# Mean of gathered item rows, fused with user state, projected to scores

A Trainium2 kernel in raw Bass, and a series of changes to it. Each change is traced through the code, then its result is given.

For each of four 128-row tiles, VectorE sorts the index keys, Pool gathers table rows into a ring of nine slots, and VectorE adds the masked rows into the PSUM buffer `total_ps`. A share of the last table row, weighted by `n_left`, and the gathers into `home` complete the sum, which leaves PSUM into `total`; the bytes of `total` first hold `bias_rows`. For tile 0, TensorE sums the slots from `DVE_FIRST` on through `kept` masks. ScalarE scales the turned sums to a mean, TensorE fuses it with the user part and projects it, first over seven resident chunks and then over nine rounds of chunk pairs, with operands split into high and low parts. Order between and within engines comes from explicit semaphore waits such as `added`, `last_added`, `home_added` and `packed`.

## The inputs

The reference program's inputs, by name, type and shape:

~~~text
r_user_rep: float32 [512, 512]
r_indices: int32 [512, 50]
L0_rec_item_embeddings: float32 [12500, 512]
L0_rec_W_fuse: float32 [1024, 512]
L0_rec_b_fuse: float32 [512]
L0_rec_W_proj: float32 [512, 12500]
L0_rec_b_proj: float32 [12500]
~~~

## The kernel

This version passes the check below. Parts that the changes do not touch are left out, as marked.

~~~python
from contextlib import ExitStack
import concourse.bass as bass
from concourse import mybir
P = 128
F32 = mybir.dt.float32
F32R = mybir.dt.float32r
I32 = mybir.dt.int32
ALU = mybir.AluOpType
ACT = mybir.ActivationFunctionType
AX_X = mybir.AxisListType.X
TILES = 4
HK = 4
CHUNK = 500
RESIDENT = 7
ROUNDS = 9
UNITS = 7
SLOTS = (11, 11, 17, 17)
LISTING = 2
LISTED = 7
SORTED = 24
RING = 9
USES = tuple(n + (t < LISTING) for t, n in enumerate(SLOTS))
START = tuple(sum(USES[:t]) for t in range(TILES))
HOME_AT = (2, 2, 2, 2)
LAPS_AT = (8, 8, 7, 7)
DVE_FIRST = 7
PE_FIRST = SLOTS[0] - DVE_FIRST
PE_LAST = 0
AHEAD = 5
TURN_EVERY = RESIDENT + 1
HOME_AFTER = (0, 7, 6, 6)
FAR = 1024.0
OUT_SLOTS = 3
BIAS_AT = (4, 5, 6, 7, 0, 2, 3)
LO_ROW = 32
GATE = 7
def retrieval_scores(nc, user_t_in, indices, table, w_fuse, b_fuse, last_item, w_proj, b_proj, out):
    H, B = user_t_in.shape
    K = indices.shape[1] // TILES
    V = table.shape[0]
    CHUNKS = V // CHUNK
    LAST = V - 1
    COLUMNS = SORTED + K
    assert B == TILES * P and H == HK * P and V % CHUNK == 0 and CHUNKS == RESIDENT + 2 * ROUNDS
    assert max(SLOTS) + 2 < SORTED < K and AHEAD + 2 * (RESIDENT - 1) == SLOTS[-1] and SLOTS[0] + 2 + LISTED <= SORTED
    user_dram = user_t_in.rearrange("(k p) n -> k p n", p=P)
    wf_dram = w_fuse.rearrange("(s k p) n -> s p k n", s=2, p=P)
    bp_dram = b_proj.rearrange("(a v) -> a v", a=1)
    out_dram = out.rearrange("(t p) v -> t p v", p=P)
    out_pairs = out.rearrange("(q s p) v -> s p q v", q=2, s=2, p=P)
    with ExitStack() as ctx:
        def sb(name, shape, dt=F32):
            return ctx.enter_context(nc.sbuf_tensor(name, shape, dt))
        def sem(name):
            return ctx.enter_context(nc.semaphore(name))
# ... lines 56 to 69 left out
        key_sorted = sb("key_sorted", [P, SORTED])
        mask = sb("mask", [P, TILES, SORTED])
        rows = sb("rows", [P, TILES, COLUMNS + 1], I32)
        lap_row = sb("lap_row", [P, TILES], I32)
# ... lines 74 to 77 left out
        laps_i = sb("laps_i", [1, TILES], I32)
        n_left = sb("n_left", [P, TILES])
        extras = sb("extras", [P, LISTING])
        too_many = sb("too_many", [P, LISTING])
# ... lines 82 to 89 left out
        with ExitStack() as first:
            def fb(name, shape, dt=F32):
                return first.enter_context(nc.sbuf_tensor(name, shape, dt))
# ... lines 93 to 96 left out
            total = fb("total", [P, H])
            last_rows = fb("last_rows", [P, H])
            wf_ret = fb("wf_ret", [P, HK, H])
            ret_t = fb("ret_t", [P, HK, P])
# ... lines 101 to 112 left out
        pairs_ps = [ctx.enter_context(nc.psum_tensor(f"pair{i}", [P, 2, 512], F32)) for i in range(4)]
# ... lines 114 to 127 left out
        fused_ps = banks[0:HK]
        total_ps = banks[4]
        wide_ps = banks[5:8]
        first_ps = wide_ps[2]
# ... lines 132 to 208 left out
        def raw_of(c):
            return c % 4
        def raw_uses(c):
            return c // 4 + 1
        def chunk_unit(of, c, k):
            if c == 0:
                return (w0_hi, w0_lo)[of][:, k:k + 2, :]
            return (w_hi, w_lo)[of][:, 2 * (c - 1) + k // 2, :, :]
        def chunk_rows(of, c, k):
            if c == 0:
                return (w0_hi, w0_lo)[of][:, k, :]
            return (w_hi, w_lo)[of][:, 2 * (c - 1) + k // 2, k % 2, :]
        def pair_chunk(i, j):
            return RESIDENT + 2 * i + j
        def pair_raw(i, j):
            return (3 - j) if i % 2 else (1 - j)
        def b_block(i, k, j):
            return raws[pair_raw(i, j)][:, 2 * k:2 * k + 2, :]
        def unit_place(i, u):
            return (2 * (RESIDENT - 1) + UNITS * (i % 2) + u) % (2 * UNITS)
        def unit(of, i, u):
            return (w_hi, w_lo)[of][:, unit_place(i, u), :, :]
        B11, T2, B21, T3, T1, T4, B22 = range(UNITS)
        LAST_GROUP = TILES * RESIDENT - 1
        def unit_source(i, u):
            return {B11: b_block(i, 0, 0), B21: b_block(i, 1, 0), B22: b_block(i, 1, 1), T3: b_block(i, 0, 1),
                    T1: t_sums[:, 0, :, :], T2: t_sums[:, 1, :, :], T4: t_sums[:, 1, :, :]}[u]
        def units_made(i, u):
            return UNITS * i + u + 1
        def pair_loads(i):
            return i // 2 + 1
        def static(t):
            return SLOTS[t] + 1
        def place(t, i):
            return (START[t] + i) % RING
        def slot_uses(t, i):
            return (START[t] + i) // RING + 1
        def last_add(t):
            return SLOTS[t] - 1 - PE_LAST if t == 1 else SLOTS[t] - 1
        def adds_done(t, i):
            return (DVE_FIRST if t else 0) + sum(last_add(u) + 1 for u in range(1, t)) + i + 1
        def turn_bank(t):
            return wide_ps[(TURN_EVERY * t - 1) % 3] if t else first_ps
        def group_bank(t, c):
            if group_of(t, c) == LAST_GROUP:
                return wide_ps[1]
            return wide_ps[(TURN_EVERY * t + c) % 3]
        def group_of(t, c):
            return RESIDENT * t + c
        def wait_copied(engine, g):
            engine.wait_ge(copied, g + 1)
        block = ctx.enter_context(nc.Block())
        @block.sync
        def _(sp):
            def load_chunk(c):
                for h in range(2):
                    if c >= 4:
                        sp.wait_ge(lo_ready, 2 * (c - 4) + h + 1)
                    sp.dma_start(raws[raw_of(c)][:, 2 * h:2 * h + 2, :], w_proj[c, :, 2 * h:2 * h + 2, :])\
                      .then_inc(w_landed[raw_of(c)][h], 16)
            def load_bias(c):
                sp.dma_start(bias[:, BIAS_AT[c]:BIAS_AT[c] + 1, 0:CHUNK],
                             bp_dram[:, c * CHUNK:(c + 1) * CHUNK].unsqueeze(1).to_broadcast([P, 1, CHUNK]))\
                  .then_inc(bias_landed[c], 16)
            def store(t, c):
                g = group_of(t, c)
                wait_copied(sp, g)
                sp.dma_start(out_dram[t, :, c * CHUNK:(c + 1) * CHUNK], out_sb[:, g % OUT_SLOTS, :])\
                  .then_inc(out_stored[g % OUT_SLOTS], 16)
            sp.dma_start(idx[:, 0:K], indices[:, 0:K]).then_inc(first_idx_landed, 16)
            for k in range(HK):
                sp.dma_start(wf_user[:, k, :], wf_dram[0, :, k, :]).then_inc(wf_user_landed[k], 16)
                if k == 0:
                    sp.dma_start(idx[:, K:TILES * K], indices[:, K:TILES * K]).then_inc(idx_landed, 16)
            sp.dma_start(last_rows[:], last_item.to_broadcast([P, H])).then_inc(last_landed, 16)
            load_chunk(0)
            sp.wait_ge(total_zeroed, 1)
# ... lines 286 to 305 left out
            def load_block(i, k, j):
                sp.dma_start(b_block(i, k, j), w_proj[pair_chunk(i, j), :, 2 * k:2 * k + 2, :])\
                  .then_inc(pair_landed[pair_raw(i, j)][k], 16)
            def load_pair(i):
                for j in range(2):
                    for k in range(2):
                        load_block(i, k, j)
            def load_pair_bias(i):
                for j in range(2):
                    c = pair_chunk(i, j)
                    sp.dma_start(pair_bias[i % 2][j].unsqueeze(1),
                                 bp_dram[:, c * CHUNK:(c + 1) * CHUNK].unsqueeze(1).to_broadcast([P, 1, CHUNK]))\
                      .then_inc(pair_bias_landed[i % 2][j], 16)
            def store_pair(i, n):
                e = 4 * i + n
                half, j = ((0, 0), (1, 1), (1, 0), (0, 1))[n]
                c = pair_chunk(i, j)
                sp.wait_ge(pair_evacuated, e + 1)
                sp.dma_start(out_pairs[half, :, :, c * CHUNK:(c + 1) * CHUNK], pair_out[e % OUT_SLOTS])\
                  .then_inc(pair_stored[e % OUT_SLOTS], 16)
# ... lines 326 to 348 left out
            for i in range(ROUNDS):
# ... lines 350 to 352 left out
                if i:
                    store_pair(i - 1, 2)
                    if i + 1 < ROUNDS and i > 0:
                        load_pair_bias(i + 1)
                    store_pair(i - 1, 3)
# ... lines 358 to 370 left out
        def _(pool):
# ... lines 372 to 379 left out
            def gather(to, column, **how):
                return nc.gpsimd.indirect_dma_start(
                    out=to, out_offset=None, in_=table,
                    in_offset=bass.IndirectOffsetOnAxis(ap=column, axis=0), **how)
            def place_free(t, i):
# ... lines 385 to 388 left out
                j = q - START[u]
                if u == 0 and j == SLOTS[0]:
                    pool.wait_ge(ret_turned, 1)
                elif u == 0 and j >= DVE_FIRST:
                    pool.wait_ge(slot_summed, j - DVE_FIRST + 1)
                elif j > last_add(u):
                    pool.wait_ge(late_summed, j - last_add(u))
                else:
                    pool.wait_ge(added, adds_done(u, j))
            def gather_home(t):
                if t:
                    pool.wait_ge(home_added, t)
                gather(home[:], rows[:, t, 0:1]).then_inc(home_landed[t], 16)
# ... lines 402 to 411 left out
            for t in range(TILES):
                for i in range(USES[t]):
                    if t == 0 and (i == 0 or (i + 1) % 8 == 0):
                        pool.wait_ge(rows_ready, (i + 1) // 8 + 1)
                    elif i == 0:
                        pool.wait_ge(rows_ready, SORTED // 8 + t)
                    if i == HOME_AT[t]:
# ... lines 419 to 423 left out
                    place_free(t, i)
                    skip = {} if t == 0 and i < RING else {"bounds_check": LAST - 1, "oob_is_err": False}
                    gather(ring[:, place(t, i), :], list_row[:, t:t + 1] if i == SLOTS[t] else rows[:, t, i + 1:i + 2],
                           **skip).then_inc(slot_landed[place(t, i)], 16)
        @block.scalar
        def _(act):
            for k in range(HK):
                act.dma_start(user_t[:, k, :], user_dram[k]).then_inc(user_landed[k], 16)
            def split_hi(c, halves=(0, 1)):
                for h in halves:
                    act.wait_ge(w_landed[raw_of(c)][h], 16 * raw_uses(c))
                    nc.scalar.copy(chunk_unit(0, c, 2 * h), raws[raw_of(c)][:, 2 * h:2 * h + 2, :])\
                      .then_inc(hi_ready, 1)
            def keep(i):
                nc.scalar.activation(kept[i], ident[:], ACT.Copy, scale=mask[:, 0, DVE_FIRST + i + 1:DVE_FIRST + i + 2])\
                  .then_inc(kept_ready, 1)
            def mean(t):
                act.wait_ge(ret_turned, t + 1)
                if t:
                    act.wait_ge(fused, HK * t)
                for k in range(HK):
                    nc.scalar.mul(ret_t[:, k, :], turn_bank(t)[:, k * P:(k + 1) * P], 1.0 / K).then_inc(ret_ready, 1)
            def share_last(t):
                act.wait_ge(n_left_ready, 1)
                act.wait_ge(last_landed, 16)
                if t == 1:
                    act.wait_ge(home_added, 1)
                else:
                    act.wait_ge(added, adds_done(t - 1, last_add(t - 1)))
                nc.scalar.activation(total_ps[:], last_rows[:], ACT.Copy, scale=n_left[:, t:t + 1]).then_inc(last_added, 1)
            def fused_hi(t, parts=range(HK)):
                for n in parts:
                    act.wait_ge(fused, HK * t + n + 1)
                    nc.scalar.activation(f_hi[:, t, n, :], fused_ps[n][:, t * P:(t + 1) * P], ACT.Identity,
                                         bias=bf_col[:, n:n + 1]).then_inc(f_hi_ready, 1)
            def keep_last(j):
                act.wait_ge(mask_ready, 2)
                act.wait_ge(fused, HK)
                nc.scalar.activation(ret_t[:, j, :], ident[:], ACT.Copy,
                                     scale=mask[:, 1, last_add(1) + j + 2:last_add(1) + j + 3]).then_inc(kept_ready, 1)
            def copy_out(t, c):
                g = group_of(t, c)
                act.wait_ge(projected, g + 1)
                if g >= OUT_SLOTS:
                    act.wait_ge(out_stored[g % OUT_SLOTS], 16 * (g // OUT_SLOTS))
                nc.scalar.copy(out_sb[:, g % OUT_SLOTS, :], group_bank(t, c)[:, 0:CHUNK]).then_inc(copied, 1)
            def store_first(c):
                act.wait_ge(copied, c + 1)
                act.dma_start(out_dram[0, :, c * CHUNK:(c + 1) * CHUNK], out_sb[:, c % OUT_SLOTS, :])\
                  .then_inc(out_stored[c % OUT_SLOTS], 16)
            def seed(t, c):
                act.wait_ge(bias_landed[c], 16)
                if c == 2:
                    act.wait_ge(ret_ready, HK * (t + 1))
                elif group_of(t, c) == LAST_GROUP:
                    act.wait_ge(copied, LAST_GROUP - 1)
                else:
                    act.wait_ge(copied, group_of(t, c - 3) + 1 if c > 2 else group_of(t - 1, RESIDENT - 2 + c) + 1)
                nc.scalar.copy(group_bank(t, c)[:, 0:CHUNK], bias[:, BIAS_AT[c], 0:CHUNK]).then_inc(seeded, 1)
            act.wait_ge(ident_ready, 1)
            act.wait_ge(mask_ready, 1)
            for i in range(PE_FIRST):
                keep(i)
            nc.scalar.copy(bias_pick, ident[:, 0:RESIDENT]).then_inc(bias_hi_ready, 1)
            act.wait_ge(bias_hi_ready, 1)
            nc.scalar.copy(bias_pick[LO_ROW:LO_ROW + RESIDENT, :],
                           ident[LO_ROW:LO_ROW + RESIDENT, LO_ROW:LO_ROW + RESIDENT]).then_inc(bias_hi_ready, 1)
            act.wait_ge(bias_rows_landed, 32)
            nc.scalar.copy(bias_split, bias_rows).then_inc(bias_hi_ready, 1)
            act.wait_ge(packed, LISTING)
            split_hi(0)
            split_hi(1)
            share_last(1)
            mean(0)
            split_hi(2, (0,))
            act.wait_ge(bf_landed, 16)
            fused_hi(0)
            split_hi(2, (1,))
            split_hi(3)
            for c in range(RESIDENT):
                if c == RESIDENT - 1:
                    share_last(2)
                    mean(1)
                copy_out(0, c)
                if c < PE_LAST:
                    keep_last(c)
                store_first(c)
                if c == 2:
                    split_hi(5)
                elif c in (0, 1):
                    split_hi(4, (c,))
                elif c in (3, 4):
                    split_hi(6, (c - 3,))
            seed(1, 0)
# ... lines 518 to 526 left out
            seed(2, 0)
            share_last(3)
            mean(2)
            copy_out(1, RESIDENT - 1)
# ... lines 531 to 538 left out
            def s_hi_of(q):
                act.wait_ge(s_summed, q + 1)
                nc.scalar.copy(s_hi[:, q, :, :, :].rearrange("p a k n -> p (a k n)"),
                               s_sum[:, :, :].rearrange("p a n -> p (a n)")).then_inc(s_hi_ready, 1)
            def unit_hi_of(i, u):
                if u in (B11, B21):
                    act.wait_ge(pair_landed[pair_raw(i, 0)][u == B21], 16 * pair_loads(i))
                elif u == B22:
                    act.wait_ge(pair_landed[pair_raw(i, 1)][1], 16 * pair_loads(i))
                else:
                    act.wait_ge(t_summed, 4 * i + {T1: 1, T2: 2, T3: 3, T4: 4}[u])
                if i < 2:
                    if unit_place(i, u) < 2 * (RESIDENT - 1):
                        act.wait_ge(projected, group_of(TILES - 1, 1 + unit_place(i, u) // 2) + 1)
                elif u in (B21,):
                    act.wait_ge(c_done, i - 1)
                elif u in (T1, B22):
                    act.wait_ge(b_done, 2 * (i - 2) + (1 if u == T1 else 2))
                else:
                    act.wait_ge(a_done, 4 * (i - 2) + {B11: 1, T2: 2, T3: 3, T4: 4}[u])
                nc.scalar.copy(unit(0, i, u), unit_source(i, u)).then_inc(unit_hi, 1)
            def keep_sum(i, n):
                act.wait_ge(a_done, 4 * i + n + 1)
                if n == 1 and i:
                    act.wait_ge(pair_evacuated, 4 * (i - 1) + 4)
                elif n == 2:
                    act.wait_ge(pair_evacuated, 4 * i + 1)
                elif n == 0 and i:
                    act.wait_ge(pair_evacuated, 4 * (i - 1) + 2)
                nc.scalar.copy(kept_sums[n % 2], a_ps[i % 2][:, :, 0:CHUNK]).then_inc(sum_kept, 1)
            def seed_b(i):
                act.wait_ge(pair_bias_landed[i % 2][1], 16 * (i // 2 + 1))
                if i:
                    act.wait_ge(pair_evacuated, 4 * (i - 1) + 4)
                else:
                    act.wait_ge(f_ready, HK * TILES)
                nc.scalar.copy(b_ps[:, :, 0:CHUNK], pair_bias[i % 2][1].unsqueeze(1).to_broadcast([P, 2, CHUNK]))\
                  .then_inc(b_seeded, 1)
            def seed_c(i):
                act.wait_ge(pair_bias_landed[i % 2][0], 16 * (i // 2 + 1))
                if i:
                    act.wait_ge(pair_evacuated, 4 * (i - 1) + 1)
                else:
                    act.wait_ge(f_ready, HK * TILES)
                nc.scalar.copy(c_ps[:, :, 0:CHUNK], pair_bias[i % 2][0].unsqueeze(1).to_broadcast([P, 2, CHUNK]))\
                  .then_inc(c_seeded, 1)
# ... lines 585 to 642 left out
        def _(dve):
            steps = [0]
            def then(instruction):
                steps[0] += 1
                instruction.then_inc(dve_step, 1)
                dve.wait_ge(dve_step, steps[0])
            def keys(a, b):
                here, raw = key[:, a:b], idx[:, a:b]
                then(nc.vector.tensor_scalar(here, raw, 0.0, float(V), ALU.is_lt, ALU.mult))
                then(nc.vector.scalar_tensor_tensor(here, raw, float(LAST), here, ALU.min, ALU.add))
                then(nc.vector.tensor_scalar(here, here, 0.0, -1.0, ALU.max, ALU.mult))
            def number():
                dve.wait_ge(numbered, 1)
                then(nc.vector.tensor_copy(places, places_i))
                dve.wait_ge(numbered, 2)
                then(nc.vector.tensor_copy(listing[:, :, :, 1].rearrange("p t j -> p (t j)"),
                                           list_row[:, 0:1].to_broadcast([P, LISTING * LISTED])))
                nc.vector.tensor_scalar(ones[:], token, 0.0, None, ALU.is_gt).then_inc(places_ready, 1)
                nc.vector.tensor_scalar(later, places, token, None, ALU.is_gt).then_inc(places_ready, 1)
            def key_of(t):
                return key[:, t * K:(t + 1) * K] if t < LISTING else rows[:, t, SORTED:COLUMNS].bitcast(F32)
            def sort(t):
                src = key_of(t)
                for n in range(SORTED // 8):
                    top = key_sorted[:, 8 * n:8 * n + 8]
                    then(nc.vector.max(top, src))
                    if t == 0:
                        nc.vector.tensor_scalar(rows[:, t, 8 * n:8 * n + 8], top, -1.0, None, ALU.mult)\
                          .then_inc(rows_ready, 1)
                    rest = key_left[:, n % 2, :]
                    then(nc.vector.match_replace(out=rest, in_to_replace=top, in_values=src, imm_value=-float(LAST)))
                    src = rest
                if t:
                    nc.vector.tensor_scalar(rows[:, t, 0:SORTED], key_sorted[:], -1.0, None, ALU.mult)\
                      .then_inc(rows_ready, 1)
                nc.vector.tensor_scalar(mask[:, t, :], key_sorted[:], -float(LAST), None, ALU.is_gt)\
                  .then_inc(mask_ready, 1)
                nc.vector.tensor_scalar(lap_row[:, t:t + 1], key_sorted[:, static(t):static(t) + 1], -1.0, None, ALU.mult)\
                  .then_inc(lap_row_set[t], 1)
                if t < LISTING:
                    then(nc.vector.tensor_scalar(listing[:, t, :, 0], key_sorted[:, static(t) + 1:static(t) + 1 + LISTED],
                                                 float(LAST), None, ALU.add))
                nc.vector.tensor_scalar(rows[:, t, SORTED:COLUMNS], src, -1.0, None, ALU.mult)\
                  .then_inc(rest_ready, 1)
                dve.wait_ge(mask_ready, t + 1)
                dve.wait_ge(rows_ready, SORTED // 8 + t)
                dve.wait_ge(rest_ready, t + 1)
            def count():
                then(nc.vector.tensor_scalar(flags, key[:], -float(LAST), None, ALU.is_gt))
                then(nc.vector.tensor_reduce(n_inner[:], flags.rearrange("p (t k) -> p t k", k=K), AX_X, ALU.add))
                nc.vector.tensor_scalar(extras[:], n_inner[:, 0:LISTING], -float(static(0) + 1), 0.0, ALU.add, ALU.max)\
                  .then_inc(counted, 1)
                then(nc.vector.tensor_copy(rows[:, LISTING:TILES, SORTED:COLUMNS].bitcast(F32),
                                           key[:, LISTING * K:TILES * K].rearrange("p (t k) -> p t k", k=K)))
            def count_columns():
                first, rest = most[:, 0:LISTING], most[:, LISTING:TILES]
                base = static(TILES - 1) + 1
                dve.wait_ge(counts_moved, 1)
                then(nc.vector.tensor_reduce(most[:], first_ps[:, :].rearrange("a (t p) -> a t p", p=P), AX_X, ALU.max))
                nc.vector.tensor_scalar(over[:, 0, LISTING:TILES], rest, base + 0.5, float(SORTED - base),
                                        ALU.is_gt, ALU.mult)
                then(nc.vector.tensor_scalar(over[:, 0, 0:LISTING], first, static(0) + 1 + LISTED + 0.5, None, ALU.is_gt))
                nc.vector.tensor_scalar(over[:, 1, LISTING:TILES], rest, SORTED + 0.5, float(K), ALU.is_gt, ALU.mult)
                then(nc.vector.scalar_tensor_tensor(too_many[:], offset_ps[:, LISTING:2 * LISTING], P + 0.5,
                                                    over[:, 0, 0:LISTING], ALU.is_gt, ALU.max))
                nc.vector.scalar_tensor_tensor(offset[:], too_many[:], FAR, offset_ps[:, 0:LISTING], ALU.mult, ALU.add)
                nc.vector.tensor_scalar(first, too_many[:], float(COLUMNS - static(0) - 1), float(static(0) + 1),
                                        ALU.mult, ALU.add)
                then(nc.vector.scalar_tensor_tensor(rest, over[:, 0, LISTING:TILES], float(base),
                                                    over[:, 1, LISTING:TILES], ALU.add, ALU.add))
                nc.vector.tensor_scalar(laps_i[:, 0:LISTING], most[0:1, 0:LISTING], float(SLOTS[0]), None, ALU.subtract)\
                  .then_inc(laps_ready, 1)
                nc.vector.tensor_scalar(laps_i[:, LISTING:TILES], most[0:1, LISTING:TILES], float(SLOTS[-1]), None,
                                        ALU.subtract).then_inc(laps_ready, 1)
            def count_left():
                then(nc.vector.tensor_tensor(taken[:, 1, :], n_inner[:], most[:], ALU.min))
                then(nc.vector.tensor_scalar(taken[:, 0, :], n_inner[:], 1.0, None, ALU.max))
                for a, b in ((0, LISTING), (LISTING, TILES)):
                    m = nc.vector.scalar_tensor_tensor(taken[:, 1, a:b], taken[:, 1, a:b], float(static(a)),
                                                       taken[:, 0, a:b], ALU.max, ALU.subtract)
                then(m)
                nc.vector.scalar_tensor_tensor(n_left[:], taken[:, 1, :], float(K), most[:], ALU.add, ALU.subtract)\
                  .then_inc(n_left_ready, 1)
                dve.wait_ge(n_left_ready, 1)
                dve.wait_ge(last_landed, 16)
            def list_spots(t):
                then(nc.vector.scalar_tensor_tensor(spot[:, t, :], places[:, 0:LISTED], offset[:, t:t + 1],
                                                    mask[:, t, static(t) + 1:static(t) + 1 + LISTED], ALU.add, ALU.mult))
                nc.vector.tensor_tensor(spots[:, t, :, :], places.unsqueeze(1).to_broadcast([P, LISTED, P]),
                                        spot[:, t, :].unsqueeze(2).to_broadcast([P, LISTED, P]), ALU.is_equal)\
                  .then_inc(spots_ready, 1)
            def list_rows(t):
                dve.wait_ge(packed, t + 1)
                nc.vector.tensor_scalar(list_row[:, t:t + 1], list_ps[:, 2 * t:2 * t + 1], -1.0, float(LAST),
                                        ALU.mult, ALU.add).then_inc(listed, 1)
                then(nc.vector.tensor_copy(list_token[:, t:t + 1], list_ps[:, 2 * t + 1:2 * t + 2]))
            def list_taken(t):
                if t:
                    dve.wait_ge(fused, HK)
                nc.vector.tensor_scalar(ret_t[:, PE_LAST, :] if t else kept[PE_FIRST], places, list_token[:, t:t + 1],
                                        None, ALU.is_equal).then_inc(list_kept, 1)
            def add(t, i):
                here = ring[:, place(t, i), :]
                dve.wait_ge(slot_landed[place(t, i)], 16 * slot_uses(t, i))
                if t == 0 and i == 0:
                    nc.vector.tensor_scalar(total_ps[:], here, mask[:, 0, 1:2], None, ALU.mult).then_inc(added, 1)
                    return
                if i == 0:
                    dve.wait_ge(last_added, t + 1)
                elif t and i == HOME_AFTER[t] + 1:
                    dve.wait_ge(home_added, t + 1)
                else:
                    dve.wait_ge(added, adds_done(t, i - 1))
                if i == last_add(t):
                    dve.wait_ge(ret_turned, t)
                nc.vector.scalar_tensor_tensor(total[:] if i == last_add(t) else total_ps[:], here,
                                               mask[:, t, i + 1:i + 2], total_ps[:], ALU.mult, ALU.add).then_inc(added, 1)
            def add_last():
                dve.wait_ge(added, adds_done(0, DVE_FIRST - 1))
                nc.vector.scalar_tensor_tensor(total_ps[:], last_rows[:], n_left[:, 0:1], total_ps[:], ALU.mult, ALU.add)\
                  .then_inc(last_added, 1)
            def add_home(t):
                if t == 0:
                    dve.wait_ge(padded, 1)
                laps = dve.value_load(laps_i[0:1, t:t + 1], min_val=2, max_val=COLUMNS - SLOTS[t])
                if t == 0:
                    dve.wait_ge(last_added, 1)
                else:
                    dve.wait_ge(added, adds_done(t, HOME_AFTER[t]))
                with dve.Fori(1, laps) as lap:
                    dve.wait_ge(home_landed[t], lap * 16 + 16)
                    nc.vector.tensor_copy(lap_row[:, t:t + 1], rows[:, t, bass.ds(lap + static(t), 1)])\
                      .then_inc(lap_row_set[t], 1)
                dve.wait_ge(home_landed[t], laps * 16)
                nc.vector.tensor_tensor(total_ps[:] if t else total[:], total_ps[:], home[:], ALU.add).then_inc(home_added, 1)
            def split_lo(c, halves=(0, 1)):
                for h in halves:
                    dve.wait_ge(hi_ready, 2 * c + h + 1)
                    raw, hi, lo = raws[raw_of(c)], chunk_unit(0, c, 2 * h), chunk_unit(1, c, 2 * h)
                    for k in range(2):
                        m = nc.vector.tensor_tensor(lo[:, k, :], raw[:, 2 * h + k, :], hi[:, k, :].bitcast(F32),
                                                    ALU.subtract)
                    m.then_inc(lo_ready, 1)
            def bias_lo():
                dve.wait_ge(bias_hi_ready, 3)
                nc.vector.tensor_tensor(bias_split[LO_ROW:LO_ROW + RESIDENT, :], bias_rows[LO_ROW:LO_ROW + RESIDENT, :],
                                        bias_split[LO_ROW:LO_ROW + RESIDENT, :].bitcast(F32), ALU.subtract)\
                  .then_inc(bias_lo_ready, 1)
            def fused_lo(t, parts=range(HK)):
                for n in parts:
                    dve.wait_ge(f_hi_ready, HK * t + n + 1)
                    nc.vector.scalar_tensor_tensor(f_lo[:, t, n, :], fused_ps[n][:, t * P:(t + 1) * P],
                                                   bf_col[:, n:n + 1], f_hi[:, t, n, :].bitcast(F32),
                                                   ALU.add, ALU.subtract).then_inc(f_ready, 1)
            def add_pair(t, i):
                add(t, i)
                add(t, i + 1)
            def f_of(a, k):
                return f_sum[:, a, 2 * k * P:2 * (k + 1) * P]
# ... lines 802 to 809 left out
            def s_start(q):
                if q:
                    dve.wait_ge(s_lo_ready, q)
                dve.wait_ge(f_summed, q + 1)
                nc.vector.tensor_tensor(s_sum[:, 0, :], f_of(1, 0), f_of(1, 1), ALU.add).then_inc(s_step, 1)
                nc.vector.tensor_tensor(s_sum[:, 2, :], f_of(0, 0), f_of(1, 0), ALU.subtract)
            def s_next(q):
                dve.wait_ge(s_step, 2 * q + 1)
                nc.vector.tensor_tensor(s_sum[:, 1, :], s_sum[:, 0, :], f_of(0, 0), ALU.subtract).then_inc(s_step, 1)
            def s_end(q):
                dve.wait_ge(s_step, 2 * q + 2)
                nc.vector.tensor_tensor(s_sum[:, 3, :], f_of(0, 1), s_sum[:, 1, :], ALU.subtract).then_inc(s_summed, 1)
            def s_lo_of(q):
                dve.wait_ge(s_hi_ready, q + 1)
                nc.vector.tensor_tensor(s_lo[:, q, :, :, :].rearrange("p a k n -> p (a k n)"),
                                        s_sum[:, :, :].rearrange("p a n -> p (a n)"),
                                        s_hi[:, q, :, :, :].rearrange("p a k n -> p (a k n)").bitcast(F32),
                                        ALU.subtract).then_inc(s_lo_ready, 1)
            def t_sum(i, n):
                here, there = [t_sums[:, x, :, :] for x in range(2)]
                if n == 1:
                    dve.wait_ge(pair_landed[pair_raw(i, 0)][0], 16 * pair_loads(i))
                    dve.wait_ge(pair_landed[pair_raw(i, 1)][0], 16 * pair_loads(i))
                    if i:
                        dve.wait_ge(unit_lo, units_made(i - 1, T1))
                    m = nc.vector.tensor_tensor(here, b_block(i, 0, 1), b_block(i, 0, 0), ALU.subtract)
                elif n == 2:
                    dve.wait_ge(pair_landed[pair_raw(i, 1)][1], 16 * pair_loads(i))
                    dve.wait_ge(t_summed, 4 * i + 1)
                    if i:
                        dve.wait_ge(unit_lo, units_made(i - 1, T4))
                    m = nc.vector.tensor_tensor(there, b_block(i, 1, 1), here, ALU.subtract)
                elif n == 3:
                    m = nc.vector.tensor_tensor(b_block(i, 0, 1), b_block(i, 1, 1), b_block(i, 0, 1), ALU.subtract)
                else:
                    dve.wait_ge(pair_landed[pair_raw(i, 0)][1], 16 * pair_loads(i))
                    dve.wait_ge(unit_lo, units_made(i, T2))
                    m = nc.vector.tensor_tensor(there, b_block(i, 1, 0), there, ALU.subtract)
                m.then_inc(t_summed, 1)
            def unit_lo_of(i, u):
                dve.wait_ge(unit_hi, units_made(i, u))
                nc.vector.tensor_tensor(unit(1, i, u), unit_source(i, u), unit(0, i, u).bitcast(F32), ALU.subtract)\
                  .then_inc(unit_lo, 1)
            def evacuate_pair(i, n):
                e = 4 * i + n
                if n == 0:
                    dve.wait_ge(c_done, i + 1)
                    dve.wait_ge(sum_kept, 3 * i + 1)
                    ps, with_it = c_ps, kept_sums[0]
                elif n == 1:
                    dve.wait_ge(b_done, 2 * i + 1)
                    dve.wait_ge(sum_kept, 3 * i + 3)
                    ps, with_it = b_ps, kept_sums[0]
                elif n == 2:
                    dve.wait_ge(a_done, 4 * i + 4)
                    ps, with_it = a_ps[i % 2], pair_bias[i % 2][0].unsqueeze(1).to_broadcast([P, 2, CHUNK])
                else:
                    dve.wait_ge(b_done, 2 * i + 2)
                    ps, with_it = b_ps, kept_sums[1]
                if e >= OUT_SLOTS:
                    dve.wait_ge(pair_stored[e % OUT_SLOTS], 16 * (e // OUT_SLOTS))
                elif e == 2:
                    for s in range(2):
                        dve.wait_ge(out_stored[s], 16 * len(range(s, TILES * RESIDENT, OUT_SLOTS)))
                nc.vector.tensor_tensor(pair_out[e % OUT_SLOTS], ps[:, :, 0:CHUNK], with_it, ALU.add)\
                  .then_inc(pair_evacuated, 1)
            number()
            dve.wait_ge(first_idx_landed, 16)
            keys(0, K)
            sort(0)
            dve.wait_ge(idx_landed, 16)
            keys(K, TILES * K)
            count()
            sort(1)
            sort(2)
            count_columns()
            list_spots(0)
            for i in range(4):
                add(0, i)
            list_rows(0)
            list_taken(0)
            list_spots(1)
            for i in range(4, DVE_FIRST):
                add(0, i)
            bias_lo()
            count_left()
            add_last()
            dve.wait_ge(laps_ready, 2)
            add_home(0)
            split_lo(0)
            list_rows(1)
            split_lo(1)
            fused_lo(0, (0,))
            fused_lo(0, (1,))
            add(1, 0)
            fused_lo(0, (2, 3))
            add(1, 1)
            list_taken(1)
            split_lo(2)
            add(1, 2)
            add(1, 3)
            split_lo(3)
            add(1, 4)
            add(1, 5)
            split_lo(4)
            add(1, 6)
            add(1, 7)
            split_lo(5, (0,))
            add_home(1)
            split_lo(5, (1,))
            split_lo(6, (0,))
# ... lines 921 to 929 left out
            for t in (1, 2):
                for c in range(RESIDENT):
                    if c < RESIDENT - 1:
                        add(t + 1, AHEAD + 2 * c)
                        add(t + 1, AHEAD + 2 * c + 1)
                        if AHEAD + 2 * c + 1 == HOME_AFTER[t + 1]:
                            add_home(t + 1)
                        if t == 1 and c == 1:
                            sort(3)
                    elif t == 1:
                        add_pair(3, 0)
                    else:
                        unit_lo_of(0, B11)
                if t == 1:
# ... lines 944 to 972 left out
            for i in range(ROUNDS):
                more = i + 1 < ROUNDS
                if more and i:
                    t_sum(i + 1, 1)
                    t_sum(i + 1, 2)
# ... lines 978 to 1007 left out
        def _(pe):
            def user_part(k):
                pe.wait_ge(user_landed[k], 16)
                pe.wait_ge(wf_user_landed[k], 16)
                for n in range(HK):
                    m = nc.tensor.matmul(fused_ps[n][:, :], wf_user[:, k, n * P:(n + 1) * P], user_t[:, k, :],
                                         start=(k == 0), stop=(k == HK - 1))
                return m
            def sum_in(rows_in, taken, first=False, last=False, ps=first_ps):
                for k in range(HK):
                    m = nc.tensor.matmul(ps[:, k * P:(k + 1) * P], rows_in[:, k * P:(k + 1) * P], taken,
                                         start=(first and k == 0), stop=last, skip_group_check=True)
                return m
# ... lines 1021 to 1030 left out
            def turn_sum(t):
                if t == 1:
                    turn_slots()
                    pe.wait_ge(added, adds_done(1, last_add(1)))
                    sum_in(total[:], ident[:], last=True, ps=turn_bank(1)).then_inc(ret_turned, 1)
                    return
                wait_copied(pe, group_of(t - 1, RESIDENT - 3))
                pe.wait_ge(added, adds_done(t, last_add(t)))
                for k in range(HK):
                    m = nc.tensor.transpose(turn_bank(t)[:, k * P:(k + 1) * P], total[:, k * P:(k + 1) * P], ident[:])
                m.then_inc(ret_turned, 1)
            def fuse(t):
                if t == 0:
                    pe.wait_ge(wf_ret_landed, 16)
                for n in range(HK):
# ... lines 1046 to 1050 left out
                    m.then_inc(fused, 1)
            def project(t, c, ps, first=False, halfway=None, on_bias=False):
                for k in range(HK):
                    if halfway is not None and k == (HK - 1 if halfway == TILES - 1 else HK // 2):
# ... lines 1055 to 1063 left out
                m.then_inc(projected, 1)
            def project_resident(t, c, halfway=None):
                g = group_of(t, c)
                if t:
# ... lines 1068 to 1070 left out
                if g == 0:
                    pe.wait_ge(bias_lo_ready, 1)
                    pe.wait_ge(listed, LISTING)
                if t == 0:
# ... lines 1075 to 1078 left out
            def sum_slot(i):
                if i < SLOTS[0]:
                    pe.wait_ge(kept_ready, i - DVE_FIRST + 1)
                else:
                    pe.wait_ge(list_kept, 1)
                pe.wait_ge(slot_landed[place(0, i)], 16 * slot_uses(0, i))
                return sum_in(ring[:, place(0, i), :], kept[i - DVE_FIRST], first=(i == DVE_FIRST), last=(i == SLOTS[0]))
            def pack_list(t):
                pe.wait_ge(spots_ready, t + 1)
                for j in range(LISTED):
                    m = nc.tensor.matmul(list_ps[:, 2 * t:2 * t + 2], spots[:, t, j, :], listing[:, t, j, :],
                                         start=(j == 0), stop=(j == LISTED - 1), skip_group_check=True)
                m.then_inc(packed, 1)
# ... lines 1092 to 1107 left out
            for i in range(DVE_FIRST, USES[0]):
# ... lines 1109 to 1111 left out
                m = sum_slot(i)
                m.then_inc(slot_summed if i < SLOTS[0] else ret_turned, 1)
            fuse(0)
            for t in range(TILES):
# ... lines 1116 to 1132 left out
            def f_rows(half, k0):
                return lambda q, k: (f_hi[:, 2 * q + half, k0 + k, :], f_lo[:, 2 * q + half, k0 + k, :])
            def s_rows(n):
                return lambda q, k: (s_hi[:, q, n, k, :], s_lo[:, q, n, k, :])
# ... lines 1137 to 1163 left out
def kernel(**inputs):
# ... lines 1165 to 1182 left out
    for name, a in laid.items():
        arrays[name] = np.ascontiguousarray(a)
        args.append(nc.dram_tensor(name, a.shape, mybir.dt.from_np(a.dtype), kind="ExternalInput").ap())
    shape = (user.shape[0], w_proj.shape[1])
    args.append(nc.dram_tensor("logits", shape, F32, kind="ExternalOutput").ap())
# ... lines 1188 to 1191 left out
~~~

## The check

Each version is built for the chip and then run in the instruction-level simulator with its race detector on. The run must end, and the outputs must be finite and agree with the reference within bounds. A version can fail by a data race (a PSUM bank conflict among them), a semaphore race, a deadlock, NaN or inf, wrong values, a read of memory that it has not written, or a refusal by the build. The simulator fills memory that was never written with NaN and refuses most reads of bytes that still belong to an earlier tile.

## Change 1, to the kernel above

~~~diff
--- before.py
+++ after.py
@@ -28,7 +28,7 @@
 PE_LAST = 0
 AHEAD = 5
 TURN_EVERY = RESIDENT + 1
-HOME_AFTER = (0, 7, 6, 6)
+HOME_AFTER = (6, 7, 6, 6)
 FAR = 1024.0
 OUT_SLOTS = 3
 BIAS_AT = (4, 5, 6, 7, 0, 2, 3)
@@ -448,7 +448,7 @@
                 act.wait_ge(last_landed, 16)
                 if t == 1:
                     act.wait_ge(home_added, 1)
-                else:
+                elif t > 1:
                     act.wait_ge(added, adds_done(t - 1, last_add(t - 1)))
                 nc.scalar.activation(total_ps[:], last_rows[:], ACT.Copy, scale=n_left[:, t:t + 1]).then_inc(last_added, 1)
             def fused_hi(t, parts=range(HK)):
@@ -488,6 +488,7 @@
             act.wait_ge(bias_hi_ready, 1)
             nc.scalar.copy(bias_pick[LO_ROW:LO_ROW + RESIDENT, :],
                            ident[LO_ROW:LO_ROW + RESIDENT, LO_ROW:LO_ROW + RESIDENT]).then_inc(bias_hi_ready, 1)
+            share_last(0)
             act.wait_ge(bias_rows_landed, 32)
             nc.scalar.copy(bias_split, bias_rows).then_inc(bias_hi_ready, 1)
             act.wait_ge(packed, LISTING)
@@ -723,8 +724,6 @@
                 then(m)
                 nc.vector.scalar_tensor_tensor(n_left[:], taken[:, 1, :], float(K), most[:], ALU.add, ALU.subtract)\
                   .then_inc(n_left_ready, 1)
-                dve.wait_ge(n_left_ready, 1)
-                dve.wait_ge(last_landed, 16)
             def list_spots(t):
                 then(nc.vector.scalar_tensor_tensor(spot[:, t, :], places[:, 0:LISTED], offset[:, t:t + 1],
                                                     mask[:, t, static(t) + 1:static(t) + 1 + LISTED], ALU.add, ALU.mult))
@@ -744,9 +743,6 @@
             def add(t, i):
                 here = ring[:, place(t, i), :]
                 dve.wait_ge(slot_landed[place(t, i)], 16 * slot_uses(t, i))
-                if t == 0 and i == 0:
-                    nc.vector.tensor_scalar(total_ps[:], here, mask[:, 0, 1:2], None, ALU.mult).then_inc(added, 1)
-                    return
                 if i == 0:
                     dve.wait_ge(last_added, t + 1)
                 elif t and i == HOME_AFTER[t] + 1:
@@ -757,18 +753,11 @@
                     dve.wait_ge(ret_turned, t)
                 nc.vector.scalar_tensor_tensor(total[:] if i == last_add(t) else total_ps[:], here,
                                                mask[:, t, i + 1:i + 2], total_ps[:], ALU.mult, ALU.add).then_inc(added, 1)
-            def add_last():
-                dve.wait_ge(added, adds_done(0, DVE_FIRST - 1))
-                nc.vector.scalar_tensor_tensor(total_ps[:], last_rows[:], n_left[:, 0:1], total_ps[:], ALU.mult, ALU.add)\
-                  .then_inc(last_added, 1)
             def add_home(t):
                 if t == 0:
                     dve.wait_ge(padded, 1)
                 laps = dve.value_load(laps_i[0:1, t:t + 1], min_val=2, max_val=COLUMNS - SLOTS[t])
-                if t == 0:
-                    dve.wait_ge(last_added, 1)
-                else:
-                    dve.wait_ge(added, adds_done(t, HOME_AFTER[t]))
+                dve.wait_ge(added, adds_done(t, HOME_AFTER[t]))
                 with dve.Fori(1, laps) as lap:
                     dve.wait_ge(home_landed[t], lap * 16 + 16)
                     nc.vector.tensor_copy(lap_row[:, t:t + 1], rows[:, t, bass.ds(lap + static(t), 1)])\
@@ -883,6 +872,7 @@
             sort(1)
             sort(2)
             count_columns()
+            count_left()
             list_spots(0)
             for i in range(4):
                 add(0, i)
@@ -892,8 +882,6 @@
             for i in range(4, DVE_FIRST):
                 add(0, i)
             bias_lo()
-            count_left()
-            add_last()
             dve.wait_ge(laps_ready, 2)
             add_home(0)
             split_lo(0)
~~~

Tile 0's last-row share moves from `add_last` on VectorE to `share_last(0)` on ScalarE, `count_left` runs earlier without its closing waits, and `add_home(0)` waits on `added` instead of `last_added`. Two things are to be checked: whether `share_last(0)` can get `n_left_ready` without any later ScalarE work, and whether `add_home(0)` writes `total[:]` only after `bias_lo` has finished reading `bias_rows`.

`share_last(0)` waits for `last_landed` 16, from an SP load with no wait in front of it, and for `n_left_ready` 1, from `count_left`, now right behind `count_columns`. Between `share_last(0)` and `act.wait_ge(packed, LISTING)` ScalarE has only the `bias_split` copy, which `bias_lo` awaits later. `packed` already needs `list_spots(1)`, which follows `count_columns`. The first place holds.

`bias_rows` lies in `total`. `bias_lo` is issued after `add(0, 6)` and signals `bias_lo_ready`. `add_home(0)` waits for `padded`, for `added` at `adds_done(0, 6)` = 7 and for `home_landed[0]`, which counts gathers. The seventh `added` increment belongs to `add(0, 6)`, one instruction before `bias_lo`.

So the write of `total[:]` is ordered after the add, but not after `bias_lo`'s read: a write-after-read race. By "VectorE: DVE Perf Modes" in the Trainium skill, an instruction whose input starts in another quadrant than the last SBUF read is held until earlier ones finish; `bias_lo` reads from partition 32 and the `tensor_copy` into `lap_row` behind it from partition 0, so by that model a chip would not be harmed and only the check's rule is broken.

Verdict: it fails with a data race.

Result: the version failed with a data race.

~~~text
RaceCondition: Single-core race (core 0)
WRITE(total) without proper synchronization with prior op READ(total) which is DVE instruction #78, but this WRITE is only synchronized with DVE instructions through #77.
Prior Instruction I-1396 : DVE TensorTensor wait:S[bias_hi_ready]>=3 out=[dt.float32r@f_lo_set+67072:[[2048, 7], [1, 500]]] in=[dt.float32@total_set+16384:[[512, 7], [1, 500]], dt.float32@f_lo_set+67072:[[2048, 7], [1, 500]]] op=AluOpType.subtract  update:S[bias_lo_ready]++1
Current Instruction I-1431 : DVE TensorTensor wait:S[home_landed0]>=R[DVE_tmp_1428] out=[dt.float32@total_set:[[512, 128], [1, 512]]] in=[dt.float32@pair2_set:[[1024, 128], [1, 512]], dt.float32@home_set:[[512, 128], [1, 512]]] op=AluOpType.add  update:S[home_added]++1
~~~

## Change 2, to the kernel above

~~~diff
--- before.py
+++ after.py
@@ -28,7 +28,7 @@
 PE_LAST = 0
 AHEAD = 5
 TURN_EVERY = RESIDENT + 1
-HOME_AFTER = (0, 7, 6, 6)
+HOME_AFTER = (6, 7, 6, 6)
 FAR = 1024.0
 OUT_SLOTS = 3
 BIAS_AT = (4, 5, 6, 7, 0, 2, 3)
@@ -448,7 +448,7 @@
                 act.wait_ge(last_landed, 16)
                 if t == 1:
                     act.wait_ge(home_added, 1)
-                else:
+                elif t > 1:
                     act.wait_ge(added, adds_done(t - 1, last_add(t - 1)))
                 nc.scalar.activation(total_ps[:], last_rows[:], ACT.Copy, scale=n_left[:, t:t + 1]).then_inc(last_added, 1)
             def fused_hi(t, parts=range(HK)):
@@ -488,6 +488,7 @@
             act.wait_ge(bias_hi_ready, 1)
             nc.scalar.copy(bias_pick[LO_ROW:LO_ROW + RESIDENT, :],
                            ident[LO_ROW:LO_ROW + RESIDENT, LO_ROW:LO_ROW + RESIDENT]).then_inc(bias_hi_ready, 1)
+            share_last(0)
             act.wait_ge(bias_rows_landed, 32)
             nc.scalar.copy(bias_split, bias_rows).then_inc(bias_hi_ready, 1)
             act.wait_ge(packed, LISTING)
@@ -744,9 +745,6 @@
             def add(t, i):
                 here = ring[:, place(t, i), :]
                 dve.wait_ge(slot_landed[place(t, i)], 16 * slot_uses(t, i))
-                if t == 0 and i == 0:
-                    nc.vector.tensor_scalar(total_ps[:], here, mask[:, 0, 1:2], None, ALU.mult).then_inc(added, 1)
-                    return
                 if i == 0:
                     dve.wait_ge(last_added, t + 1)
                 elif t and i == HOME_AFTER[t] + 1:
@@ -883,6 +881,7 @@
             sort(1)
             sort(2)
             count_columns()
+            count_left()
             list_spots(0)
             for i in range(4):
                 add(0, i)
@@ -892,8 +891,6 @@
             for i in range(4, DVE_FIRST):
                 add(0, i)
             bias_lo()
-            count_left()
-            add_last()
             dve.wait_ge(laps_ready, 2)
             add_home(0)
             split_lo(0)
~~~

Tile 0's last-row share now seeds `total_ps` from ScalarE through `share_last(0)`, with `count_left` called earlier, the `add_last` call dropped and `add_home` left as it was. Two things are to be checked: whether `add_home(0)` reads `total_ps[:]` only after `add(0, DVE_FIRST - 1)` has completed, and whether it writes `total[:]` only after `bias_lo` has finished reading `bias_rows`.

`add_home(0)` takes the branch `dve.wait_ge(last_added, 1)`. That count now comes from `share_last(0)`, and `add(0, 0)` has already waited for it, so it is met before any of the seven adds. `add(0, 6)` waits for `added` 6, which covers `add(0, 5)`, and raises the count to 7. After it VectorE waits for `bias_hi_ready` 3, `laps_ready` 2, `padded`, `last_added` 1 and `home_landed[0]`. None of these is the count that `add(0, 6)` raises. The final `tensor_tensor` therefore reads `total_ps[:]` with no wait covering the last write to it: a race.

`bias_lo` signals `bias_lo_ready`, and `add_home(0)` does not wait for it, so the write of `total[:]` over `bias_rows` is unordered too. It is the same instruction, whose read precedes its write, so the `total_ps` fault is met first.

By "VectorE: DVE Perf Modes" in the Trainium skill, a change of start quadrant holds an instruction until earlier ones finish. `bias_lo`, at partition 32, stands between, so only the check's rule is broken.

Verdict: it fails with a data race.

Result: the version failed with a data race.

~~~text
RaceCondition: Single-core race (core 0)
READ(pair2) without proper synchronization with prior op WRITE(pair2) which is DVE instruction #77, but this READ is only synchronized with DVE instructions through #76.
Prior Instruction I-1396 : DVE TensorScalarPtr wait:S[added]>=6 out=[dt.float32@pair2_set:[[1024, 128], [1, 512]]] in=[dt.float32@ring_set+3072:[[4608, 128], [1, 512]], dt.float32@mask_set+7:[[96, 128], [1, 1]], dt.float32@pair2_set:[[1024, 128], [1, 512]]] op0=AluOpType.mult reverse0=False op1=AluOpType.add reverse1=False apply_transpose=False is_tensor_scalar_addr=False is_scalar_tensor_tensor=True is_tensor_tensor_scan=False negate_second_output=False  update:S[added]++1
[cut]
~~~

## Change 3, to the kernel above

~~~diff
--- before.py
+++ after.py
@@ -28,7 +28,7 @@
 PE_LAST = 0
 AHEAD = 5
 TURN_EVERY = RESIDENT + 1
-HOME_AFTER = (0, 7, 6, 6)
+HOME_AFTER = (6, 7, 6, 6)
 FAR = 1024.0
 OUT_SLOTS = 3
 BIAS_AT = (4, 5, 6, 7, 0, 2, 3)
@@ -448,7 +448,7 @@
                 act.wait_ge(last_landed, 16)
                 if t == 1:
                     act.wait_ge(home_added, 1)
-                else:
+                elif t > 1:
                     act.wait_ge(added, adds_done(t - 1, last_add(t - 1)))
                 nc.scalar.activation(total_ps[:], last_rows[:], ACT.Copy, scale=n_left[:, t:t + 1]).then_inc(last_added, 1)
             def fused_hi(t, parts=range(HK)):
@@ -488,6 +488,7 @@
             act.wait_ge(bias_hi_ready, 1)
             nc.scalar.copy(bias_pick[LO_ROW:LO_ROW + RESIDENT, :],
                            ident[LO_ROW:LO_ROW + RESIDENT, LO_ROW:LO_ROW + RESIDENT]).then_inc(bias_hi_ready, 1)
+            share_last(0)
             act.wait_ge(bias_rows_landed, 32)
             nc.scalar.copy(bias_split, bias_rows).then_inc(bias_hi_ready, 1)
             act.wait_ge(packed, LISTING)
@@ -723,8 +724,6 @@
                 then(m)
                 nc.vector.scalar_tensor_tensor(n_left[:], taken[:, 1, :], float(K), most[:], ALU.add, ALU.subtract)\
                   .then_inc(n_left_ready, 1)
-                dve.wait_ge(n_left_ready, 1)
-                dve.wait_ge(last_landed, 16)
             def list_spots(t):
                 then(nc.vector.scalar_tensor_tensor(spot[:, t, :], places[:, 0:LISTED], offset[:, t:t + 1],
                                                     mask[:, t, static(t) + 1:static(t) + 1 + LISTED], ALU.add, ALU.mult))
@@ -744,9 +743,6 @@
             def add(t, i):
                 here = ring[:, place(t, i), :]
                 dve.wait_ge(slot_landed[place(t, i)], 16 * slot_uses(t, i))
-                if t == 0 and i == 0:
-                    nc.vector.tensor_scalar(total_ps[:], here, mask[:, 0, 1:2], None, ALU.mult).then_inc(added, 1)
-                    return
                 if i == 0:
                     dve.wait_ge(last_added, t + 1)
                 elif t and i == HOME_AFTER[t] + 1:
@@ -765,10 +761,9 @@
                 if t == 0:
                     dve.wait_ge(padded, 1)
                 laps = dve.value_load(laps_i[0:1, t:t + 1], min_val=2, max_val=COLUMNS - SLOTS[t])
+                dve.wait_ge(added, adds_done(t, HOME_AFTER[t]))
                 if t == 0:
-                    dve.wait_ge(last_added, 1)
-                else:
-                    dve.wait_ge(added, adds_done(t, HOME_AFTER[t]))
+                    dve.wait_ge(bias_lo_ready, 1)
                 with dve.Fori(1, laps) as lap:
                     dve.wait_ge(home_landed[t], lap * 16 + 16)
                     nc.vector.tensor_copy(lap_row[:, t:t + 1], rows[:, t, bass.ds(lap + static(t), 1)])\
@@ -883,6 +878,7 @@
             sort(1)
             sort(2)
             count_columns()
+            count_left()
             list_spots(0)
             for i in range(4):
                 add(0, i)
@@ -892,8 +888,6 @@
             for i in range(4, DVE_FIRST):
                 add(0, i)
             bias_lo()
-            count_left()
-            add_last()
             dve.wait_ge(laps_ready, 2)
             add_home(0)
             split_lo(0)
~~~

Tile 0's last-row share moves to `share_last(0)` on ScalarE, `count_left` runs earlier without its closing waits, and `add_home(0)` waits on `added` and `bias_lo_ready`. Two things are to be checked: whether those waits order `add_home(0)` after every earlier access to `total_ps` and `total`, and whether `share_last(0)` can get `n_left_ready` without any later ScalarE work.

`add(0, 0)` waits for `last_added` 1, raised by `share_last(0)` when its write of `total_ps` completes, and each later `add(0, i)` waits for `added` i. `add_home(0)` waits for `adds_done(0, 6)` = 7, so the share and all seven adds are complete before it reads `total_ps`. `bias_rows` lies in `total`: ScalarE copies it after `bias_rows_landed` 32, giving the third `bias_hi_ready` increment, and `bias_lo` reads it after `bias_hi_ready` 3. `bias_lo_ready` 1 marks that read complete, so the write of `total[:]` follows both readers.

`n_left_ready` comes from `count_left`, directly behind `count_columns`. Between `share_last(0)` and `act.wait_ge(packed, LISTING)` ScalarE has only the `bias_split` copy, which `bias_lo` awaits after the adds. The kernel's later ScalarE work already stands behind `packed` 2, hence behind `list_spots(1)`, which follows `count_columns`. Nothing before `count_left` can need it. The waits removed from `count_left` served `add_last`, which is no longer called; `share_last(0)` has its own for `n_left_ready` and `last_landed`.

Verdict: it passes the check.

Result: the version passed the check.

## Change 4, on top of change 3

~~~diff
--- before.py
+++ after.py
@@ -28,7 +28,7 @@
 PE_LAST = 0
 AHEAD = 5
 TURN_EVERY = RESIDENT + 1
-HOME_AFTER = (6, 7, 6, 6)
+HOME_AFTER = (0, 7, 6, 6)
 FAR = 1024.0
 OUT_SLOTS = 3
 BIAS_AT = (4, 5, 6, 7, 0, 2, 3)
@@ -448,7 +448,7 @@
                 act.wait_ge(last_landed, 16)
                 if t == 1:
                     act.wait_ge(home_added, 1)
-                elif t > 1:
+                else:
                     act.wait_ge(added, adds_done(t - 1, last_add(t - 1)))
                 nc.scalar.activation(total_ps[:], last_rows[:], ACT.Copy, scale=n_left[:, t:t + 1]).then_inc(last_added, 1)
             def fused_hi(t, parts=range(HK)):
@@ -488,7 +488,6 @@
             act.wait_ge(bias_hi_ready, 1)
             nc.scalar.copy(bias_pick[LO_ROW:LO_ROW + RESIDENT, :],
                            ident[LO_ROW:LO_ROW + RESIDENT, LO_ROW:LO_ROW + RESIDENT]).then_inc(bias_hi_ready, 1)
-            share_last(0)
             act.wait_ge(bias_rows_landed, 32)
             nc.scalar.copy(bias_split, bias_rows).then_inc(bias_hi_ready, 1)
             act.wait_ge(packed, LISTING)
@@ -878,7 +877,6 @@
             sort(1)
             sort(2)
             count_columns()
-            count_left()
             list_spots(0)
             for i in range(4):
                 add(0, i)
@@ -888,6 +886,8 @@
             for i in range(4, DVE_FIRST):
                 add(0, i)
             bias_lo()
+            count_left()
+            add_last()
             dve.wait_ge(laps_ready, 2)
             add_home(0)
             split_lo(0)
~~~

The `share_last(0)` call is removed, `count_left` and `add_last` are called after `bias_lo` again, and `HOME_AFTER[0]` returns to 0. Two things are to be checked: whether `add_last` reads `n_left` and `last_rows` only after both are completely written, and whether the wait of `add(0, 0)` on `last_added` is met by an increment that does not itself depend on that add.

`count_left` writes `n_left[:]` with `.then_inc(n_left_ready, 1)` and ends there. `add_last` waits for `added` at `adds_done(0, 6)` = 7, a count of the seven adds, and then reads `last_rows[:]` and `n_left[:, 0:1]`. Neither function waits for `n_left_ready` or `last_landed`, so both reads are unordered. That fault stands behind `add(0, 0)` on VectorE and is never reached.

`add(0, 0)` has no branch of its own in the version it starts from: it waits for `last_added` 1. `add_last` would raise it, but follows `add(0, 6)` on the same queue. On ScalarE the first source is now `share_last(1)`, behind `split_hi(0)`, `split_hi(1)` and `act.wait_ge(packed, LISTING)`, a wait for 2. `packed` rises once per `pack_list`, and `pack_list(1)` waits for `spots_ready` 2. `list_spots(0)` gives 1; `list_spots(1)` stands after `add(0, 0)` to `add(0, 3)`.

VectorE waits for ScalarE, ScalarE for TensorE and TensorE for VectorE, with `last_added` 0 and `spots_ready` 1. The run cannot end.

Verdict: it deadlocks.

Result: the version deadlocked.

~~~text
DeadlockException: Deadlock detected!
simulate(): machine quiescent with 34 timeline(s) still parked — deadlock:
  Core 0: DVE waits for ACT, ACT waits for PE, PE waits for DVE.
  The program has branches, so an instruction said to be still to come may never run.
  Core 0: DVE is stuck at I-1357 (TensorScalarPtr, kernel.py:753): last_added (Sem173) is 0 and must be >= 1. ACT I-676 (Activation, kernel.py:453) would add 1, but comes 6 instructions after I-665, where ACT is stuck; 3 more instructions would add to it.
  Core 0: ACT is stuck at I-665 (EventSemaphore, just before kernel.py:435): p
~~~

## Change 5, on top of change 3

~~~diff
--- before.py
+++ after.py
@@ -28,7 +28,7 @@
 PE_LAST = 0
 AHEAD = 5
 TURN_EVERY = RESIDENT + 1
-HOME_AFTER = (6, 7, 6, 6)
+HOME_AFTER = (0, 7, 6, 6)
 FAR = 1024.0
 OUT_SLOTS = 3
 BIAS_AT = (4, 5, 6, 7, 0, 2, 3)
@@ -753,10 +753,6 @@
                     dve.wait_ge(ret_turned, t)
                 nc.vector.scalar_tensor_tensor(total[:] if i == last_add(t) else total_ps[:], here,
                                                mask[:, t, i + 1:i + 2], total_ps[:], ALU.mult, ALU.add).then_inc(added, 1)
-            def add_last():
-                dve.wait_ge(added, adds_done(0, DVE_FIRST - 1))
-                nc.vector.scalar_tensor_tensor(total_ps[:], last_rows[:], n_left[:, 0:1], total_ps[:], ALU.mult, ALU.add)\
-                  .then_inc(last_added, 1)
             def add_home(t):
                 if t == 0:
                     dve.wait_ge(padded, 1)
~~~

`HOME_AFTER[0]` goes from 6 to 0, which lowers the `added` count that `add_home(0)` waits for, and the definition of `add_last` is deleted. Two things are to be checked: whether `add_home(0)` reads `total_ps[:]` only after `add(0, DVE_FIRST - 1)` has completed, and whether `share_last(0)` alone raises `last_added` as far as `add(0, 0)` waits.

`adds_done(0, 0)` is 1, so the wait on `added` in `add_home(0)` now covers only `add(0, 0)`. The wait `dve.wait_ge(bias_lo_ready, 1)` remains. Its increment comes from the subtraction in `bias_lo`, issued on VectorE after `add(0, 6)`. By "VectorE: DVE Perf Modes" in the Trainium skill, an instruction whose input starts in another quadrant than the last SBUF read is held until every earlier VectorE instruction has finished. `add(0, 6)` reads `ring` from partition 0 and `bias_lo` reads from `LO_ROW` = 32, so when `bias_lo_ready` is 1 all seven adds have finished. The check goes by the wait: its messages above name the VectorE instructions "through" which an access is synchronized, so a wait on `bias_lo` covers the adds issued before it. The read of `total_ps[:]` is ordered after `add(0, DVE_FIRST - 1)`, and the write of `total[:]` after `bias_lo`.

`add(0, 0)` waits for `last_added` at `t + 1` = 1. `share_last(0)` gives exactly that one increment, after `n_left_ready` from `count_left`, which VectorE issues before the adds. `share_last(1)` to `share_last(3)` give the second to fourth, awaited by `add(1, 0)` to `add(3, 0)`. In the version it starts from `add_last` is defined but not called, so deleting it takes away no increment.

Verdict: it passes the check.

Result: the version passed the check.

## Change 6, on top of change 5

~~~diff
--- before.py
+++ after.py
@@ -28,7 +28,7 @@
 PE_LAST = 0
 AHEAD = 5
 TURN_EVERY = RESIDENT + 1
-HOME_AFTER = (0, 7, 6, 6)
+HOME_AFTER = (6, 7, 6, 6)
 FAR = 1024.0
 OUT_SLOTS = 3
 BIAS_AT = (4, 5, 6, 7, 0, 2, 3)
@@ -757,9 +757,10 @@
                 if t == 0:
                     dve.wait_ge(padded, 1)
                 laps = dve.value_load(laps_i[0:1, t:t + 1], min_val=2, max_val=COLUMNS - SLOTS[t])
-                dve.wait_ge(added, adds_done(t, HOME_AFTER[t]))
                 if t == 0:
-                    dve.wait_ge(bias_lo_ready, 1)
+                    dve.wait_ge(last_added, 1)
+                else:
+                    dve.wait_ge(added, adds_done(t, HOME_AFTER[t]))
                 with dve.Fori(1, laps) as lap:
                     dve.wait_ge(home_landed[t], lap * 16 + 16)
                     nc.vector.tensor_copy(lap_row[:, t:t + 1], rows[:, t, bass.ds(lap + static(t), 1)])\
~~~

`HOME_AFTER[0]` goes from 0 to 6, and `add_home(0)` waits on `last_added` in place of `added` and `bias_lo_ready`. Two things are to be checked: whether `add_home(0)` writes `total[:]` only after `bias_lo` has finished reading `bias_rows`, and whether it reads `total_ps[:]` only after `add(0, DVE_FIRST - 1)` has completed.

`bias_lo` reads `bias_rows`, which lies in `total`, and signals `bias_lo_ready`. `add_home(0)` now waits for `padded`, `last_added` 1 and `home_landed[0]`, and before it VectorE waits for `laps_ready` 2. The wait for `bias_lo_ready` is gone, so its write of `total[:]` is not ordered after that read.

For `total_ps[:]`, `last_added` reaches 1 through `share_last(0)`, and `add(0, 0)` has already waited for that, so the new wait says nothing about any add. `add(0, 6)` itself waits for `added` 6, which covers `add(0, 5)`; the seventh increment, its own, is awaited nowhere between it and `add_home(0)`. `HOME_AFTER[0]` = 6 does not help, because the `else` branch that uses it is taken only for `t` above 0. The final `tensor_tensor` reads `total_ps[:]` with the write of `add(0, 6)` unsynchronised, and this read is met before the same instruction's write of `total[:]`.

On a chip `bias_lo`, starting in another quadrant, is held until the add finishes, so the broken rule is the check's: between two such VectorE instructions the order must come from a wait or an explicit drain.

Verdict: it fails with a data race.

Result: the version failed with a data race.

~~~text
RaceCondition: Single-core race (core 0)
READ(pair2) without proper synchronization with prior op WRITE(pair2) which is DVE instruction #77, but this READ is only synchronized with DVE instructions through #76.
Prior Instruction I-1394 : DVE TensorScalarPtr wait:S[added]>=6 out=[dt.float32@pair2_set:[[1024, 128], [1, 512]]] in=[dt.float32@ring_set+3072:[[4608, 128], [1, 512]], dt.float32@mask_set+7:[[96, 128], [1, 1]], dt.float32@pair2_set:[[1024, 128], [1, 512]]] op0=AluOpType.mult reverse0=False op1=AluOpType.add reverse1=False apply_transpose=False is_tensor_scalar_addr=False is_scalar_tensor_tensor=True is_tensor_tensor_scan=False negate_second_output=False  update:S[added]++1
[cut]
~~~

## Change 7, on top of change 5

~~~diff
--- before.py
+++ after.py
@@ -28,7 +28,7 @@
 PE_LAST = 0
 AHEAD = 5
 TURN_EVERY = RESIDENT + 1
-HOME_AFTER = (0, 7, 6, 6)
+HOME_AFTER = (6, 7, 6, 6)
 FAR = 1024.0
 OUT_SLOTS = 3
 BIAS_AT = (4, 5, 6, 7, 0, 2, 3)
@@ -724,6 +724,8 @@
                 then(m)
                 nc.vector.scalar_tensor_tensor(n_left[:], taken[:, 1, :], float(K), most[:], ALU.add, ALU.subtract)\
                   .then_inc(n_left_ready, 1)
+                dve.wait_ge(n_left_ready, 1)
+                dve.wait_ge(last_landed, 16)
             def list_spots(t):
                 then(nc.vector.scalar_tensor_tensor(spot[:, t, :], places[:, 0:LISTED], offset[:, t:t + 1],
                                                     mask[:, t, static(t) + 1:static(t) + 1 + LISTED], ALU.add, ALU.mult))
~~~

`HOME_AFTER[0]` goes from 0 to 6, raising the `added` count that `add_home(0)` waits for, and `count_left` again ends with VectorE waits on `n_left_ready` and `last_landed`. Two things are to be checked: whether both waits in `count_left` are met without any later VectorE work, and whether `added` reaches `adds_done(0, HOME_AFTER[0])` from adds issued before `add_home(0)`.

`count_left` ends with `dve.wait_ge(n_left_ready, 1)` and `dve.wait_ge(last_landed, 16)`. The first is met by the instruction just before it, which writes `n_left[:]` and carries `.then_inc(n_left_ready, 1)`. The second is met by SP's load of `last_rows`, which stands after the loads of `idx` and `wf_user`; SP issues all of them without a wait. Neither needs later VectorE work. `share_last(0)` waits for the same two counts, so it needs no later VectorE work either.

`adds_done(0, 6)` is 7. Before `add_home(0)` VectorE issues four adds in `range(4)` and three in `range(4, DVE_FIRST)`, seven increments of `added`. `add(0, 0)` waits for `last_added` 1 from `share_last(0)`; each following add waits for `added` equal to its index. Their ring places are 0 to 6, first uses of nine slots, so each waits for one gather, a count of 16. The seventh increment marks the final write to `total_ps` for these adds. The wait for `bias_lo_ready` 1 stays, so the write of `total[:]` follows the read of `bias_rows`.

Verdict: it passes the check.

Result: the version passed the check.
